# A change to a kernel

A Trainium2 kernel in raw Bass. Each change is traced through the code before it is run; then its result is given, and at the end why.

## The inputs

The reference program's inputs, by name, type and shape:

~~~text
x: float32 [32, 128, 128]
ctx_1024: float32 [32, 77, 128]
itok_BxS_1_4095: int32 [32, 128]
mask_BxS2_bk0: bool [32, 77]
g_xattn: float32 [4]
g_ffn: float32 [4]
L0_xattn_W_lin: float32 [256, 128]
L0_xattn_b_lin: float32 [128]
L0_xattn_W_gate: float32 [256, 128]
L0_xattn_b_gate: float32 [128]
L0_ffn_W_fc: float32 [512, 128]
L0_ffn_W_proj: float32 [128, 512]
L1_xattn_in_proj_weight: float32 [384, 128]
L1_xattn_in_proj_bias: float32 [384]
L1_xattn_out_w: float32 [128, 128]
L1_xattn_out_b: float32 [128]
L1_ffn_gate_w: float32 [8, 128]
L1_ffn_w1: float32 [8, 128, 256]
L1_ffn_w2: float32 [8, 256, 128]
L1_ffn_w3: float32 [8, 128, 256]
L2_xattn_rms_scale: float32 [128]
L2_xattn_q_w: float32 [4, 128, 32]
L2_xattn_kv_w: float32 [2, 1, 128, 32]
L2_xattn_out_w: float32 [4, 32, 128]
L2_ffn_W1: float32 [8, 128, 512]
L2_ffn_b1: float32 [8, 512]
L2_ffn_W2: float32 [8, 512, 128]
L2_ffn_b2: float32 [8, 128]
L2_ffn_Wg: float32 [128, 8]
L2_ffn_bg: float32 [8]
L3_xattn_Wq: float32 [128, 128]
L3_xattn_bq: float32 [128]
L3_xattn_Wk: float32 [128, 128]
L3_xattn_bk: float32 [128]
L3_xattn_Wv: float32 [128, 128]
L3_xattn_bv: float32 [128]
L3_xattn_Wo: float32 [128, 128]
L3_xattn_bo: float32 [128]
L3_ffn_Wg: float32 [8, 128]
L3_ffn_W1: float32 [8, 256, 128]
L3_ffn_W2: float32 [8, 128, 256]
L3_ffn_W3: float32 [8, 256, 128]
~~~

## The kernel

This version passes the check below. Parts that the changes do not touch are left out, as marked.

~~~python
from contextlib import ExitStack
import numpy as np
import concourse.bass as bass
from concourse import mybir
ALU = mybir.AluOpType
ACT = mybir.ActivationFunctionType
AX = mybir.AxisListType
F32 = mybir.dt.float32
BF16 = mybir.dt.bfloat16
F16 = mybir.dt.float16
I32 = mybir.dt.int32
U32 = mybir.dt.uint32
U8 = mybir.dt.uint8
P = 128
B, T, D = 32, 128, 128
S = 77
NT = B * T // P
# ... lines 18 to 20 left out
def cnt(value):
    return max(value, 0) if isinstance(value, int) else value
def span(n, size):
    return bass.ds(n * size, size)
# ... lines 25 to 27 left out
        self.two = self.v % 2
def pipeline(eng, units, lag, unroll, step):
    first, full = -(-(lag + unroll) // unroll), units // unroll
    def straight(t):
        step(lambda k: Unit(0, t - k, unroll) if 0 <= t - k < units else None)
    for t in range(first * unroll):
        straight(t)
    with eng.Fori(first, full) as i:
        for u in range(unroll):
            step(lambda k, u=u: Unit(i, u - k, unroll))
    for t in range(full * unroll, units + lag):
        straight(t)
# ... lines 40 to 52 left out
    def sb(self, name, shape, dtype=F32):
        return self.ctx.enter_context(self.nc.sbuf_tensor(f"{self.prefix}_{name}", shape, dtype))
# ... lines 55 to 107 left out
def rstd_block(nc, g, name, rms=False):
    with ExitStack() as ctx:
        m = Memory(nc, ctx, name)
        a, b = m.sb("a", [P, NT]), m.sb("b", [P, NT])
        shifted, rooted = m.sem("shifted"), m.sem("rooted")
# ... lines 113 to 118 left out
        def _(dve):
            ch = Chain(dve, shifted)
# ... lines 121 to 131 left out
            if rms:
# ... lines 133 to 139 left out
        def _(act):
            act.wait_ge(shifted, STEPS)
            act.activation(b[:, :], a[:, :], ACT.Sqrt).then_inc(rooted, 1)
            if rms:
                act.wait_ge(shifted, STEPS + 4)
# ... lines 145 to 172 left out
def l0_scores(nc, g, io, attn, sumsq, xn_all, xT_all):
    with ExitStack() as ctx:
# ... lines 175 to 183 left out
        normed, turned, copied, scored, tenthed, leaked, squared = (
            m.sem(k) for k in ("normed", "turned", "copied", "scored", "tenthed", "leaked", "squared"))
        block = ctx.enter_context(nc.Block())
        @block.sync
        def _(sp):
            def step(at):
                if k := at(0):
                    sp.wait_ge(scored, cnt(k.n - 3))
                    sp.dma_start(ctxT[:, k.v, :], io["ctxT"][bass.ds(k.n, 1), :, :].rearrange("a p s -> p (a s)")
                                 ).then_inc(ctx_in[k.v], 16)
            pipeline(sp, NT, 0, 4, step)
        @block.vector
        def _(dve):
# ... lines 197 to 205 left out
            pipeline(dve, NT, 3, 4, step)
        @block.tensor
        def _(pe):
            def step(at):
                if k := at(0):
                    pe.wait_ge(normed, k.n * 2 + 1)
                    pe.wait_ge(copied, cnt(k.n * 2 - 2))
                    pe.transpose(pT[k.two][:, 0:T], xn[:, k.two, :], g.ident[:, :]).then_inc(turned, 1)
                if k := at(1):
# ... lines 215 to 217 left out
                    pe.matmul(pS[k.two][0:S, 0:T], ctxT[:, k.v, :], xT[:, k.two, :],
                              start=True, stop=True).then_inc(scored, 1)
            pipeline(pe, NT, 3, 4, step)
        @block.scalar
        def _(act):
            def step(at):
                if k := at(0):
                    act.wait_ge(turned, k.n + 1)
                    act.wait_ge(scored, cnt(k.n - 1))
                    act.copy(xT[:, k.two, :], pT[k.two][:, 0:T]).then_inc(copied, 1)
                    act.copy(tile_of(xT_all, k.n), pT[k.two][:, 0:T]).then_inc(copied, 1)
                if k := at(1):
                    act.wait_ge(scored, k.n + 1)
# ... lines 231 to 237 left out
            pipeline(act, NT, 3, 4, step)
def l0_norms(nc, g, sumsq, root, nine):
    with ExitStack() as ctx:
        m = Memory(nc, ctx, "a0n")
        shifted, rooted = m.sem("shifted"), m.sem("rooted")
        block = ctx.enter_context(nc.Block())
        @block.vector
        def _(dve):
            ch = Chain(dve, shifted)
# ... lines 247 to 252 left out
        def _(act):
            act.wait_ge(shifted, 1)
            act.activation(root[:, :], sumsq[:, :], ACT.Sqrt).then_inc(rooted, 1)
def l0_mix(nc, g, io, attn, nine, xn_all, xT_all):
    with ExitStack() as ctx:
# ... lines 258 to 277 left out
        def _(sp):
# ... lines 279 to 284 left out
            pipeline(sp, NT, 0, 4, step)
# ... lines 286 to 289 left out
        def _(act):
            def step(at):
                if k := at(0):
# ... lines 293 to 300 left out
                    act.copy(xT[:, k.two, :], tile_of(xT_all, k.n)).then_inc(x_copied, 1)
                if k := at(1):
                    act.wait_ge(summed, k.n + 1)
                    act.wait_ge(ctx_part, cnt(k.n - 1))
                    act.copy(numT[:, k.two, :], pN[k.two][:, 0:T]).then_inc(num_copied, 1)
# ... lines 306 to 310 left out
            pipeline(act, NT, 4, 4, step)
        @block.tensor
        def _(pe):
# ... lines 314 to 332 left out
            pipeline(pe, NT, 4, 4, step)
        @block.vector
        def _(dve):
# ... lines 336 to 360 left out
            pipeline(dve, NT, 4, 4, step)
SPIKES = 5
def l0_feed_forward(nc, g, io):
    FC = 512 // P
    with ExitStack() as ctx:
# ... lines 366 to 377 left out
        def _(dve):
# ... lines 379 to 390 left out
                    for _ in range(1, SPIKES):
                        ch.link(dve.scalar_tensor_tensor(drive[:, :], before, 1.0, yy, ALU.is_gt, ALU.subtract))
                        ch.link(dve.scalar_tensor_tensor(mem[:, :], before, 0.9, drive[:, :], ALU.mult, ALU.subtract))
                        ch.link(dve.scalar_tensor_tensor(count[:, :], mem[:, :], 1.0, count[:, :], ALU.is_gt, ALU.add))
                        before = mem[:, :]
                    add_into_x(dve, g, ch, count[:, :], fifth[:, 0:1], k.n)
                    assert ch.n == K
            pipeline(dve, NT, 4, 4, step)
        @block.tensor
        def _(pe):
            pe.wait_ge(g.weights_in["L0f"], 16 * len(g.loads["L0f"]))
            def step(at):
                if k := at(1):
                    pe.wait_ge(copied, k.n + 1)
                    pe.wait_ge(relued, cnt(k.n - 1))
                    for c in range(FC):
                        mm = pe.matmul(pH[k.two][:, c * T:(c + 1) * T], g.w_fc[:, c * P:(c + 1) * P], xT[:, k.two, :],
                                       start=True, stop=True)
                    mm.then_inc(hidden, 1)
                if k := at(0):
                    pe.wait_ge(normed, k.n + 1)
                    pe.wait_ge(copied, cnt(k.n - 1))
                    pe.transpose(pT[k.two][:, 0:T], xn[:, k.two, :], g.ident[:, :]).then_inc(turned, 1)
                if k := at(3):
                    pe.wait_ge(squared, k.n + 1)
                    pe.wait_ge(y_copied, cnt(k.n - 1))
                    for c in range(FC):
                        mm = pe.matmul(pY[k.two][:, 0:D], sq[:, k.two, c * T:(c + 1) * T], g.w_proj[:, c, :],
                                       start=(c == 0), stop=(c == FC - 1))
                    mm.then_inc(projected, 1)
            pipeline(pe, NT, 4, 4, step)
        @block.scalar
        def _(act):
            def step(at):
                if k := at(1):
                    act.wait_ge(hidden, k.n + 1)
                    act.wait_ge(squared, cnt(k.n - 1))
                    act.activation(act1[:, k.two, :], pH[k.two][:, 0:FC * T], ACT.Relu).then_inc(relued, 1)
                if k := at(0):
                    act.wait_ge(turned, k.n + 1)
                    act.wait_ge(hidden, cnt(k.n - 1))
                    act.copy(xT[:, k.two, :], pT[k.two][:, 0:T]).then_inc(copied, 1)
                if k := at(3):
                    act.wait_ge(projected, k.n + 1)
                    act.wait_ge(spiked, cnt(k.n - 1) * K)
                    act.copy(y[:, k.two, :], pY[k.two][:, 0:D]).then_inc(y_copied, 1)
            pipeline(act, NT, 4, 4, step)
        @block.gpsimd
        def _(pool):
            def step(at):
                if k := at(2):
                    pool.wait_ge(relued, k.n + 1)
                    pool.wait_ge(projected, cnt(k.n - 1))
                    pool.tensor_tensor(sq[:, k.two, :], act1[:, k.two, :], act1[:, k.two, :], ALU.mult
                                       ).then_inc(squared, 1)
            pipeline(pool, NT, 4, 4, step)
MASK_FILL = -2.3819763e38
HIGH = 3.3e38
class Heads:
    def __init__(self, name, heads, wq, wk, wv, wo, load, gate, rope=None, rms=False, bq=None, bk=None, bv=None,
                 bo=None):
        self.name, self.heads, self.width = name, heads, D // heads
        self.wq, self.wk, self.wv, self.wo = wq, wk, wv, wo
        self.load, self.gate, self.rope, self.rms = load, gate, rope, rms
        self.bq, self.bk, self.bv, self.bo = bq, bk, bv, bo
        per = 512 // S
        self.banks = [(h, min(per, heads - h)) for h in range(0, heads, per)]
        self.chunks = -(-heads * PITCH // P)
        self.groups = [range(c, min(c + 4, self.chunks)) for c in range(0, self.chunks, 4)]
        self.blocks = len(self.groups)
PITCH = 80
PERIOD = 5
FIRST_HEAD = (0, 1, 3, 4, 5)
def attention(nc, g, io, a):
    H, W = a.heads, a.width
    SB = len(a.banks)
    with ExitStack() as ctx:
        m = Memory(nc, ctx, a.name)
# ... lines 469 to 475 stand in the diff
        nmax, total, over = m.sb("nmax", [P, 2, H]), m.sb("total", [P, 2, H]), m.sb("over", [P, 2, H])
        overx, overT, oT = m.sb("overx", [P, 2, D]), m.sb("overT", [P, 2, T]), m.sb("oT", [P, 2, T])
        pF, pQ, pO = m.ps("pF"), m.ps("pQ"), m.ps("pO")
        pS = m.ps("pS", (P, SB, 512))
        pE = [m.ps(f"pE{i}") for i in range(2)]
        ctx_in = [m.sem(f"ctx_in{i}") for i in range(4)]
        (cleared, wide_bias, bias_product, bias_steps, scaled, normed, turned, x_copied, q_made, q_steps, q_turned,
         q_copied, k_made, k_copied, spread, v_taken, scored, shifted, exped, summed, spread_over, over_turned,
         over_copied, roped, ceiled, v_spread, ex_turned, ex_copied, weighted, divided, projected, added, biased, ctx_normed, ctx_turned,
         ctx_copied) = (m.sem(k) for k in (
             "cleared", "wide_bias", "bias_product", "bias_steps", "scaled", "normed", "turned", "x_copied", "q_made",
             "q_steps", "q_turned", "q_copied", "k_made", "k_copied", "spread", "v_taken", "scored",
             "shifted", "exped", "summed", "spread_over", "over_turned", "over_copied", "roped", "ceiled", "v_spread", "ex_turned", "ex_copied",
# ... lines 489 to 495 stand in the diff
        if a.bo is not None:
            bv_wide, out_bias = m.sb("bv_wide", [P, P]), m.sb("out_bias", [P, D])
        SHIFT = 3 if a.rms else 2 * SB
        QSTEPS, QREADY = {None: (1, 1), "tables": (6, 5), "positions": (1, None)}[a.rope]
        ROPE = 4
        CLEARED = 3
        KC = 2 * T
        VC = KC + 2 * S if a.rms else T
        block = ctx.enter_context(nc.Block())
        def ex_heads(two):
            return ex[:, two, 0:H * PITCH].rearrange("p (h x) -> p h x", x=PITCH)[:, :, 0:S]
        def rows_of(slot, c):
            start = c * P % PITCH
            return ctxT[:, slot, :, :].rearrange("p a x -> p (a x)")[:, start:start + P]
        @block.sync
        def _(sp):
            def step(at):
                if k := at(0):
                    if a.rms:
                        sp.wait_ge(ctx_normed, cnt(k.n - 3))
                        sp.dma_start(ctxr[:, k.v, :], tile_rows(io["ctx"], k.n)).then_inc(ctx_in[k.v], 16)
                    else:
                        sp.wait_ge(q_made, cnt(k.n - 3))
                        sp.dma_start(ctxT[:, k.v, :, 0:S], tile_rows(io["ctxT"], k.n).unsqueeze(1).broadcast_to(
                            [P, 3, S])).then_inc(ctx_in[k.v], 16)
            sp.wait_ge(cleared, CLEARED)
            pipeline(sp, NT, 0, 4, step)
        @block.gpsimd
        def _(pool):
            for t in (vS, ex, ctxT):
                pool.memset(t[:], 0.0).then_inc(cleared, 1)
            if a.bo is not None:
                pool.wait_ge(bias_steps, 2)
            def rope(k):
                ch = Chain(pool, roped, k.n * ROPE)
                pool.wait_ge(q_steps, k.n * QSTEPS + QSTEPS)
                pool.wait_ge(q_turned, cnt(k.n - 1))
                pool.wait_ge(roped, k.n * ROPE)
                q0, q2 = (v.rearrange("p (h c f) -> p h c f", c=2, f=W // 2)
                          for v in (biased_q[:, k.two, :], swapped[:, :]))
                cos, sin = tile_of(g.cos_q, k.n), tile_of(g.sin_q, k.n)
                for half in range(2):
                    ch.mark(pool.tensor_tensor(
                        q2[:, :, half, :], q0[:, :, 1 - half, :],
                        wide(sin[:, half * W // 2:(half + 1) * W // 2], H), ALU.mult))
                ch.link(pool.tensor_tensor(qrow[:, k.two, :].rearrange("p (g f) -> p g f", f=W // 2),
                                           biased_q[:, k.two, :].rearrange("p (g f) -> p g f", f=W // 2),
                                           wide(cos, 2 * H), ALU.mult))
# ... lines 544 to 550 stand in the diff
                                       over[:, e.two, :].unsqueeze(2).broadcast_to([P, H, W]),
                                       g.ones[:, 0:D].rearrange("p (h w) -> p h w", h=H), ALU.mult
                                       ).then_inc(spread_over, 1)
                    if a.bo is not None:
                        pool.wait_ge(normed, e.n + 1)
                        pool.tensor_tensor(tile_of(g.x, e.n), tile_of(g.x, e.n), out_bias[:, :], ALU.add
                                           ).then_inc(biased, 1)
# ... lines 558 to 567 stand in the diff
                    else:
                        pool.wait_ge(k_copied, k.n + 1)
                    pool.wait_ge(scored, cnt(k.n - 1) * SB)
                    pool.tensor_tensor(kS[:, k.two, :, :], wide(kT[:, k.two, :], H), heads_mask(g, a),
# ... lines 572 to 584 stand in the diff
            if a.bo is not None:
                pe.wait_ge(wide_bias, 1)
                pe.matmul(pO[:, 0:D], bv_wide[:, :], a.wo, start=True, stop=True).then_inc(bias_product, 1)
                pe.wait_ge(bias_steps, 1)
            if a.rms:
                pe.wait_ge(scaled, 3)
            def turn(k, b):
                pe.wait_ge(ex_copied, cnt(k.n * a.blocks + b - 1))
                r = (k.two * a.blocks + b) % 2
                for j, c in enumerate(a.groups[b]):
                    t = pe.transpose(pE[r][:, j * T:(j + 1) * T], ex[:, k.two, c * P:(c + 1) * P], g.ident[:, :])
                t.then_inc(ex_turned, 1)
            def weigh(k, b):
                pe.wait_ge(ex_copied, k.n * a.blocks + b + 1)
# ... lines 599 to 605 stand in the diff
                for c in range(min(a.chunks, PERIOD)):
                    if a.rms:
                        t = pe.matmul(pQ[:, VC + c * W:VC + (c + 1) * W], rows_of(k.two, c), a.wv, start=True, stop=True)
                    else:
                        wv = a.wv.rearrange("p (g x) -> p g x", g=2)[:, :, W * FIRST_HEAD[c]:W * (FIRST_HEAD[c] + 3)]
                        t = pe.matmul(pQ[:, VC + c * 6 * W:VC + (c + 1) * 6 * W], rows_of(k.v, c), wv, start=True,
                                      stop=True)
                t.then_inc(q_made, 1)
            def q_and_k(k):
                pe.wait_ge(x_copied, k.n + 1)
                pe.wait_ge(v_taken, cnt(k.n))
                if a.rms:
                    pe.matmul(pQ[:, 0:T], a.wq[:, 0:D], xT[:, k.two, :], start=True, stop=True)
                    pe.matmul(pQ[:, T:2 * T], a.wq[:, D:2 * D], xT[:, k.two, :], start=True, stop=True)
                    pe.wait_ge(ctx_normed, k.n + 1)
                    pe.transpose(pF[:, 0:S], ctxn[:, k.two, :], g.ident[0:S, 0:S]).then_inc(ctx_turned, 1)
                    pe.wait_ge(ctx_copied, k.n + 1)
                    c = ctxT[:, k.two, 0, 0:S]
                    pe.matmul(pQ[:, KC:KC + S], a.wk[:, 0:D], c, start=True, stop=True)
                    pe.matmul(pQ[:, KC + S:KC + 2 * S], a.wk[:, D:2 * D], c, start=True, stop=True)
                    make_v(k)
                    return
                pe.wait_ge(ctx_in[k.v], k.round * 16 + 16)
                pe.matmul(pF[:, 0:S], a.wk, ctxT[:, k.v, 0, 0:S], start=True, stop=True).then_inc(k_made, 1)
                if a.rope == "positions":
                    pe.matmul(pQ[:, 0:D], xT[:, k.two, :], a.wq, start=True, stop=True)
                else:
# ... lines 633 to 639 stand in the diff
                        pe.wait_ge(q_steps, c.n * QSTEPS + QREADY)
                    else:
                        pe.wait_ge(q_copied, c.n + 1)
# ... lines 643 to 655 stand in the diff
                    pe.wait_ge(exped, e.n + 1)
                    turn(e, 0)
                if k:
                    q_and_k(k)
# ... lines 660 to 687 stand in the diff
                act.wait_ge(ex_turned, e.n * a.blocks + b + 1)
                act.wait_ge(weighted, cnt(e.n * a.blocks + b - 1))
                r = (e.two * a.blocks + b) % 2
# ... lines 691 to 697 stand in the diff
                    act.copy(xT[:, k.two, :], pF[:, 0:T]).then_inc(x_copied, 1)
                if e and not a.rms:
                    copy_heads(e, 0)
                if k and a.rms:
                    act.wait_ge(ctx_turned, k.n + 1)
                    act.wait_ge(q_made, cnt(k.n - 1))
                    act.copy(ctxT[:, k.two, :, 0:S], wide(pF[:, 0:S], 3)).then_inc(ctx_copied, 1)
                elif k:
                    act.wait_ge(k_made, k.n + 1)
# ... lines 707 to 727 stand in the diff
            dve.wait_ge(g.gates_done, 1)
            dve.wait_ge(cleared, CLEARED)
            gate = g.tanh_gate[:, a.gate:a.gate + 1]
            if a.bo is not None:
                dve.tensor_scalar(bv_wide[:, :], g.ones[:, 0:P], a.bv, None, ALU.mult).then_inc(wide_bias, 1)
                dve.wait_ge(bias_product, 1)
                ch = Chain(dve, bias_steps)
# ... lines 735 to 740 stand in the diff
                ch = Chain(dve, shifted, k.n * SHIFT)
                dve.wait_ge(scored, k.n * SB + 1)
                dve.wait_ge(ex_turned, cnt(k.n - 1) * a.blocks)
                if a.rms:
# ... lines 745 to 753 stand in the diff
                    return
                for j, (h, n) in enumerate(a.banks):
                    dve.wait_ge(scored, k.n * SB + j + 1)
                    ch.mark(dve.tensor_reduce(nmax[:, k.two, h:h + n],
                                              pS[:, j, 0:n * S].rearrange("p (h s) -> p h s", h=n), AX.X, ALU.max,
                                              negate=True))
                if between:
                    between()
                for j, (h, n) in enumerate(a.banks):
                    dve.wait_ge(shifted, k.n * SHIFT + j + 1)
                    ch.mark(dve.tensor_tensor(ex_heads(k.two)[:, h:h + n, :],
                                              pS[:, j, 0:n * S].rearrange("p (h s) -> p h s", h=n),
                                              nmax[:, k.two, h:h + n].unsqueeze(2).broadcast_to([P, n, S]), ALU.add))
                assert ch.n == SHIFT
            def take_q(k):
                ch = Chain(dve, q_steps, k.n * QSTEPS)
                dve.wait_ge(q_made, k.n + 1)
                if a.rope is None:
                    dve.wait_ge(scored, cnt(k.n - 1) * SB)
                    ch.mark(dve.tensor_scalar(qT[:, k.two, :], pQ[:, 0:T], a.bq, None, ALU.add))
                elif a.rope == "tables":
                    dve.wait_ge(scored, cnt(k.n - 1))
                    r1, r2, k1, k2 = rq[:, 0, :], rq[:, 1, :], rk[:, 0, :], rk[:, 1, :]
                    ch.mark(dve.tensor_tensor(r1, pQ[:, 0:T], g.rope_q[:, 0, :], ALU.mult))
                    ch.mark(dve.tensor_tensor(r2, pQ[:, T:2 * T], g.rope_q[:, 1, :], ALU.mult))
                    ch.mark(dve.tensor_tensor(k1, pQ[:, KC:KC + S], g.rope_k[:, 0, :], ALU.mult))
                    ch.link(dve.tensor_tensor(k2, pQ[:, KC + S:KC + 2 * S], g.rope_k[:, 1, :], ALU.mult))
                    ch.mark(dve.tensor_tensor(qT[:, k.two, :], r1, r2, ALU.add))
                    dve.wait_ge(spread, cnt(k.n - 1))
                    ch.mark(dve.tensor_tensor(kT[:, k.two, :], k1, k2, ALU.add))
                else:
                    dve.wait_ge(roped, cnt(k.n - 1) * ROPE)
                    ch.mark(dve.tensor_tensor(biased_q[:, k.two, :], pQ[:, 0:D], a.bq, ALU.add))
                assert ch.n == QSTEPS
            def take_v(k):
                C = a.chunks
                if a.rms:
# ... lines 791 to 803 stand in the diff
                        dve.wait_ge(biased, o.n + 1)
                    add_into_x(dve, g, Chain(dve, added, o.n * ADD_STEPS), pO[:, 0:D], gate, o.n)
                if k:
                    dve.wait_ge(turned, cnt(k.n - 1))
                    layer_norm(dve, g, xn[:, k.two, :], k.n).then_inc(normed, 1)
                    if a.rms:
                        dve.wait_ge(ctx_in[k.v], k.round * 16 + 16)
                        dve.wait_ge(ctx_turned, cnt(k.n - 1))
                        dve.tensor_scalar(ctxn[:, k.two, :], ctxr[:, k.v, :], g.ctx_rstd[:, bass.ds(k.n, 1)], None,
                                          ALU.mult).then_inc(ctx_normed, 1)
                if e:
                    dve.wait_ge(exped, e.n + 1)
                    dve.wait_ge(spread_over, cnt(e.n - 1))
                    dve.tensor_reduce(total[:, e.two, :], ex_heads(e.two), AX.X, ALU.add).then_inc(summed, 1)
                    dve.wait_ge(summed, e.n * 2 + 1)
                    dve.reciprocal(over[:, e.two, :], total[:, e.two, :]).then_inc(summed, 1)
                if c:
                    shift(c, add_in if o else None)
                elif o:
                    add_in()
                if k:
                    take_q(k)
                    take_v(k)
                if e:
                    dve.wait_ge(weighted, e.n * a.blocks + a.blocks)
# ... lines 829 to 835 stand in the diff
    return g.head_mask[a.heads].unsqueeze(2).broadcast_to([P, a.heads, S])
def tile_rows(ap, n):
    return ap[bass.ds(n, 1), :, :].rearrange("a p s -> p (a s)")
def ctx_rms(nc, g):
    with ExitStack() as ctx:
        m = Memory(nc, ctx, "cr")
        a, b = m.sb("a", [S, NT]), m.sb("b", [S, NT])
        shifted, rooted = m.sem("shifted"), m.sem("rooted")
        block = ctx.enter_context(nc.Block())
        @block.vector
        def _(dve):
            dve.wait_ge(g.weights_in["L2a"], 16 * len(g.loads["L2a"]))
            ch = Chain(dve, shifted)
            ch.mark(dve.tensor_scalar(a[:, :], g.ctx_sum2[:, :], 1.0 / D, 1e-6, ALU.mult, ALU.add))
            ch.mark(dve.tensor_scalar(g.rms_scale[:, :], g.rms_scale[:, :], 1.0, None, ALU.add))
            dve.wait_ge(rooted, 1)
            ch.mark(dve.reciprocal(g.ctx_rstd[:, :], b[:, :]))
        @block.scalar
        def _(act):
            act.wait_ge(shifted, 1)
            act.activation(b[:, :], a[:, :], ACT.Sqrt).then_inc(rooted, 1)
ROPE_BASE = 10000.0
TWO_PI = (6.28125, 0.0019350051879882812, 3.0199159819e-07)
NEAREST = 12582912.0
HALF_PI = 1.5707963267948966
def rope_angles(nc, g):
    F = 4
    with ExitStack() as ctx:
        m = Memory(nc, ctx, "ra")
        pos = m.sb("posf", [P, NT])
        ang, turns, low = m.sb("ang", [P, NT, F]), m.sb("turns", [P, NT, F]), m.sb("low", [P, NT, F])
        steps, waved = m.sem("steps"), m.sem("waved")
        READY = 11
        block = ctx.enter_context(nc.Block())
        @block.vector
        def _(dve):
            dve.wait_ge(g.weights_in["L3a"], 16 * len(g.loads["L3a"]))
            ch = Chain(dve, steps)
            ch.link(dve.tensor_scalar(pos[:, :], g.pos[:, :], 1.0, None, ALU.mult))
            for f in range(F):
                inverse = float(np.float32(1.0) / np.float32(ROPE_BASE) ** np.float32(2 * f / (2 * F)))
                last = dve.tensor_scalar(ang[:, :, f], pos[:, :], inverse, None, ALU.mult)
                (ch.mark if f < F - 1 else ch.link)(last)
            ch.link(dve.tensor_scalar(turns[:, :, :], ang[:, :, :], 1.0 / (2 * np.pi), NEAREST, ALU.mult, ALU.add))
            ch.link(dve.tensor_scalar(turns[:, :, :], turns[:, :, :], -NEAREST, None, ALU.add))
            for part in TWO_PI:
                ch.link(dve.scalar_tensor_tensor(ang[:, :, :], turns[:, :, :], -part, ang[:, :, :], ALU.mult, ALU.add))
            ch.link(dve.tensor_scalar(ang[:, :, :], ang[:, :, :], 3.1415925, -3.1415925, ALU.min, ALU.max))
            ch.link(dve.scalar_tensor_tensor(low[:, :, :], ang[:, :, :], -1.0, ang[:, :, :], ALU.mult, ALU.min))
            ch.mark(dve.tensor_scalar(low[:, :, :], low[:, :, :], HALF_PI, None, ALU.add))
            assert ch.n == READY + 2
            dve.wait_ge(waved, 2)
            ch.mark(dve.tensor_scalar(g.sin_q[:, :, 0:F], g.sin_q[:, :, F:2 * F], -1.0, None, ALU.mult))
        @block.scalar
        def _(act):
            act.wait_ge(steps, READY + 2)
            act.activation(g.sin_q[:, :, F:2 * F], ang[:, :, :], ACT.Sin).then_inc(waved, 1)
            act.activation(g.cos_q[:, :, :], low[:, :, :], ACT.Sin).then_inc(waved, 1)
class Mixture:
    def __init__(self, name, kind, choices, tiles, row, hidden, load, gate, wg, bg, w_up, w_down, b_up=None,
                 b_down=None):
        self.name, self.kind, self.choices, self.tiles, self.row = name, kind, choices, tiles, row
        self.hidden, self.load, self.gate = hidden, load, gate
        self.wg, self.bg, self.w_up, self.w_down, self.b_up, self.b_down = wg, bg, w_up, w_down, b_up, b_down
CHOICES = 2
TOP2_TILES = -(-(CHOICES * NT + E - 1) // 4) * 4
CAPACITY = B * T // E
CHOSEN_TILES = B * T // P
NOWHERE = 60000.0
def moe_front(nc, g, mix, rows, logits):
    with ExitStack() as ctx:
        m = Memory(nc, ctx, mix.name + "f")
        xn = m.sb("xn", [P, 4, D])
        xT = m.sb("xT", [P, 2, T])
        pT, pG = ([m.ps(f"{k}{i}") for i in range(2)] for k in ("pT", "pG"))
        stored = [m.sem(f"stored{i}") for i in range(4)]
        normed, turned, copied, scored, biased = (m.sem(k) for k in ("normed", "turned", "copied", "scored", "biased"))
        block = ctx.enter_context(nc.Block())
        @block.vector
        def _(dve):
# ... lines 916 to 919 left out
            def step(at):
# ... lines 921 to 924 left out
                if k := at(2):
                    dve.wait_ge(scored, k.n + 1)
                    dve.tensor_tensor(tile_of(logits, k.n), pG[k.two][:, 0:E], mix.bg, ALU.add).then_inc(biased, 1)
            pipeline(dve, NT, 3, 4, step)
        @block.tensor
        def _(pe):
            for name in ("moe", mix.load):
                pe.wait_ge(g.weights_in[name], 16 * len(g.loads[name]))
            def step(at):
                if k := at(1):
                    pe.wait_ge(copied, k.n + 1)
                    pe.wait_ge(biased, cnt(k.n - 1))
                    pe.matmul(pG[k.two][:, 0:E], xT[:, k.two, :], mix.wg, start=True, stop=True).then_inc(scored, 1)
                if k := at(0):
                    pe.wait_ge(normed, k.n + 1)
                    pe.wait_ge(copied, cnt(k.n - 1))
                    pe.transpose(pT[k.two][:, 0:T], xn[:, k.v, :], g.ident[:, :]).then_inc(turned, 1)
            pipeline(pe, NT, 3, 4, step)
        @block.scalar
        def _(act):
            def step(at):
                if k := at(0):
                    act.wait_ge(turned, k.n + 1)
                    act.wait_ge(scored, cnt(k.n - 1))
                    act.copy(xT[:, k.two, :], pT[k.two][:, 0:T]).then_inc(copied, 1)
            pipeline(act, NT, 3, 4, step)
        @block.sync
        def _(sp):
# ... lines 953 to 956 left out
            pipeline(sp, NT, 3, 4, step)
# ... lines 958 to 963 left out
def route_top2(nc, g, mix, logits, slots, weight, tile_expert, parity):
    with ExitStack() as ctx:
# ... lines 966 to 980 left out
        def _(dve):
# ... lines 982 to 984 left out
            if mix.kind == "softmax_first":
                ch.link(dve.tensor_reduce(row[:, :], logits[:, :, :], AX.X, ALU.max, negate=True))
                ch.link(dve.tensor_tensor(sc[:, :, :], logits[:, :, :], each_expert(row[:, :]), ALU.add))
                note("shifted")
# ... lines 989 to 1009 left out
            else:
                ch.link(dve.tensor_tensor(value[1][:, :], value[1][:, :], value[0][:, :], ALU.subtract))
                note("shifted")
# ... lines 1013 to 1046 left out
        def _(act):
            act.wait_ge(steps, marks["shifted"])
# ... lines 1049 to 1056 left out
def build_index(nc, g, mix, slots, index):
    C, N = mix.choices, mix.tiles
    own = mix.kind == "experts_choose"
    reach = N // E if own else N
    with ExitStack() as ctx:
# ... lines 1062 to 1077 left out
        def _(dve):
# ... lines 1079 to 1096 left out
            pipeline(dve, NT, 0, 4, step)
# ... lines 1098 to 1100 left out
        def _(pe):
            pe.wait_ge(cleared, 1)
            pe.matmul(pI[:, 0:N], zero[:, :], zero[:, 0:N], start=True, stop=True)
            def step(at):
                k = at(0)
                pe.wait_ge(made, k.n * K + K)
                for c in range(C):
                    to = slice(c * reach, (c + 1) * reach) if own else slice(0, N)
                    mm = pe.matmul(pI[:, to], columns[:, k.two, c, :], value[:, k.two, c, :], start=False, stop=True,
                                   skip_group_check=True)
                mm.then_inc(placed, 1)
            pipeline(pe, NT, 0, 4, step)
def choose_tokens(nc, g, mix, logits, slots, weight, rows):
    H2, R2 = 2, NT // 2
    with ExitStack() as ctx:
# ... lines 1116 to 1134 left out
        def _(dve):
# ... lines 1136 to 1147 left out
            ch.link(dve.tensor_scalar(diag[:, :], g.ident[0:E, 0:E], best8[:, :], None, ALU.mult))
            product("best")
            ch.link(dve.tensor_tensor(shift[:, :, :], logits[:, :, :], each_tile(pM[:, 0:E]), ALU.subtract))
            marks["shifted"] = ch.n
# ... lines 1152 to 1219 left out
        def _(act):
            act.wait_ge(steps, marks["shifted"])
            act.activation(shift[:, :, :], shift[:, :, :], ACT.Exp).then_inc(exped, 1)
        @block.tensor
        def _(pe):
# ... lines 1225 to 1231 left out
            for h in range(H2):
                pe.transpose(pL[:, h * P:(h + 1) * P], logits[:, h * R2:(h + 1) * R2, :].rearrange("p n e -> p (n e)"),
                             g.ident[:, :])
            pe.transpose(pM[0:E, 0:P], best[:, :], g.ident[:, :]).then_inc(counted, 1)
# ... lines 1236 to 1251 left out
            for h in range(H2):
                t = pe.transpose(pL[:, h * P:(h + 1) * P], run[:, h, :], g.ident[:, :])
# ... lines 1254 to 1261 left out
def run_experts(nc, g, mix, rows, index, tile_expert, parity, results):
    N, R, FH = mix.tiles, mix.row, mix.hidden
    HC = FH // P
    gelu, chosen = mix.kind == "logits_first", mix.kind == "experts_choose"
    with ExitStack() as ctx:
# ... lines 1267 to 1281 left out
        if chosen:
            to, share, noted = m.sb("to", [P, 4], U32), m.sb("share", [P, 4]), m.sem("noted")
# ... lines 1284 to 1291 left out
        def _(pool):
# ... lines 1293 to 1296 left out
            def step(at):
# ... lines 1298 to 1311 left out
                if chosen and (k := at(7)):
# ... lines 1313 to 1319 left out
                    pool.indirect_dma_start(results, bass.IndirectOffsetOnAxis(ap=to[:, k.v:k.v + 1], axis=0),
                                            y[:, k.v, :], None, compute_op=ALU.add).then_inc(y_out[k.v], 16)
            pipeline(pool, N, 8, 4, step)
# ... lines 1323 to 1326 left out
        def _(sp):
# ... lines 1328 to 1334 left out
            pipeline(sp, N, 8, 4, step)
# ... lines 1336 to 1338 left out
        def _(pe):
            def step(at):
# ... lines 1341 to 1346 left out
                if k := at(3):
                    pe.wait_ge(xg_in[k.v], k.round * 16 + 16)
                    pe.wait_ge(x_copied, cnt(k.n - 1))
                    pe.transpose(pX[k.two][:, 0:P], xg[:, k.v, 0:D], g.ident[:, :]).then_inc(turned, 1)
                if k := at(5 + gelu):
                    pe.wait_ge(gates, k.n * GATE + GATE)
                    pe.wait_ge(h_copied, cnt(k.n - 1))
                    for c in range(HC):
                        t = pe.transpose(pH[k.two][:, c * P:(c + 1) * P], gated[:, k.two, c * P:(c + 1) * P],
                                         g.ident[:, :])
# ... lines 1357 to 1365 left out
            pipeline(pe, N, 8, 4, step)
        @block.scalar
        def _(act):
            def step(at):
                if k := at(3):
                    act.wait_ge(turned, k.n + 1)
                    act.wait_ge(upped, cnt(k.n - 1))
                    act.copy(xT[:, k.two, :], pX[k.two][:, 0:P]).then_inc(x_copied, 1)
                if k := at(5 + gelu):
                    act.wait_ge(h_turned, k.n + 1)
                    act.wait_ge(downed, cnt(k.n - 1))
                    act.copy(hT[:, k.two, :], pH[k.two][:, 0:FH]).then_inc(h_copied, 1)
# ... lines 1378 to 1386 left out
            pipeline(act, N, 8, 4, step)
        @block.vector
        def _(dve):
            def step(at):
# ... lines 1391 to 1424 left out
                if k := at(6 + gelu):
# ... lines 1426 to 1432 left out
                    elif chosen:
# ... lines 1434 to 1436 left out
                        ch.mark(dve.tensor_scalar(to[:, k.v:k.v + 1], index[:, bass.ds(k.n, 1)], 1.0, None, ALU.mult))
                    else:
                        ch.mark(dve.tensor_scalar(y[:, k.v, :], pY[k.two][:, 0:D], 1.0, None, ALU.mult))
            pipeline(dve, N, 8, 4, step)
def combine_top2(nc, g, mix, results, slots, weight):
    C = CHOICES
    with ExitStack() as ctx:
# ... lines 1444 to 1452 left out
        def _(pool):
# ... lines 1454 to 1465 left out
            pipeline(pool, NT, 3, 4, step)
        @block.vector
        def _(dve):
# ... lines 1469 to 1480 left out
            pipeline(dve, NT, 3, 4, step)
def mixture(nc, g, mix, rows, results):
    C, N = mix.choices, mix.tiles
# ... lines 1484 to 1501 left out
def build(nc, io, out):
    with ExitStack() as ctx:
# ... lines 1504 to 1511 left out
        g.ident = m.sb("ident", [P, P])
# ... lines 1513 to 1527 left out
        g.up16, g.before, g.ones16 = m.sb("up16", [P, P], F16), m.sb("before", [P, P], BF16), m.sb("ones16", [P, P], BF16)
# ... lines 1529 to 1538 left out
        g.mask8 = mask_words[:, :].bitcast(U8)
# ... lines 1540 to 1542 left out
        w = {
            "start": [(g.ident[:, :], io["ident"]), (g.gates[:, 0:4], row_bcast(io["g_xattn"])),
# ... lines 1545 to 1580 left out
        heads2 = Heads("a2", 4, w2[:, 0:2 * D], w2[:, 2 * D:4 * D], w2[:, 4 * D:4 * D + 32], w2[:, 4 * D + 32:],
                       "L2a", 2, rope="tables", rms=True)
        heads3 = Heads("a3", 16, w3[:, 0:D], w3[:, D:2 * D], w3[:, 2 * D:3 * D], w3[:, 3 * D:], "L3a", 3,
                       rope="positions", bq=b3[:, 2:2 + D], bk=b3[:, 0:1], bv=b3[:, 1:2], bo=b3[:, 2 + D:])
        blocks = [
# ... lines 1586 to 1589 left out
            lambda: (rstd_block(nc, g, "r4", rms=True), ctx_rms(nc, g), attention(nc, g, io, heads2)),
# ... lines 1591 to 1596 left out
        for b in (BLOCKS or range(8)):
            blocks[b]()
# ... lines 1599 to 1607 left out
def kernel(**inputs):
# ... lines 1609 to 1620 left out
    def rope(positions):
        angle = positions.astype(np.float32)[None, :] / timescale[part % 16][:, None]
# ... lines 1623 to 1626 left out
    def chunks(v):
        return v.reshape(E, -1, P, D).transpose(2, 0, 1, 3).reshape(P, -1)
    at = np.arange(P)
# ... lines 1630 to 1635 left out
    arrays = {
        "own": own.reshape(P, -1).astype(np.float32),
        "own_of3": np.repeat(own_of3, 8, axis=2).reshape(P, -1).astype(np.float32),
        "up1": beside(np.concatenate([a["L1_ffn_w1"], a["L1_ffn_w3"]], axis=2)), "down1": chunks(a["L1_ffn_w2"]),
        "up3": beside(np.concatenate([a["L3_ffn_W1"], a["L3_ffn_W3"]], axis=1).transpose(0, 2, 1)),
        "down3": chunks(a["L3_ffn_W2"].transpose(0, 2, 1)),
        "up2": beside(a["L2_ffn_W1"]), "down2": chunks(a["L2_ffn_W2"]),
# ... lines 1643 to 1656 left out
        "ident": np.eye(P, dtype=np.float32),
# ... lines 1658 to 1664 left out
        "rope_q": rope(np.arange(S, S + T)), "rope_k": rope(np.arange(S)),
# ... lines 1666 to 1680 left out
~~~

## The check

Each version is built for the chip and then run in the instruction-level simulator with its race detector on. The run must end, and the outputs must be finite and agree with the reference within bounds. A version can fail by a data race, a semaphore race, a deadlock, NaN or inf, wrong values, a read of memory that it has not written, or a refusal by the build. The simulator fills memory that was never written with NaN and refuses most reads of bytes that still belong to an earlier tile. The race detector takes semaphore waits and drains, with what follows from them, as order. Queue order serves between TensorE's matmuls and transposes, except in the row-tile case below; on another engine it does not order a compute instruction's write after an earlier compute instruction's read, whatever the distance. It also counts as data races, when nothing orders them, two engines on one PSUM bank and 32-partition quadrant, reads included; two matmuls from different row tiles of one tiling mode into one bank and quadrant; and two Pool instructions in which different Q7 cores both read or both write the same 16 partitions, the cores being counted from each operand's start partition. A wait on an engine's compute instruction covers its earlier compute instructions. Most reads of SBUF or PSUM bytes last written under another tensor's name are refused, padding included.

## Change 1, to the kernel above

~~~diff
--- before.py
+++ after.py
@@ -469,7 +469,7 @@
         xn, xT = m.sb("xn", [P, 2, D]), m.sb("xT", [P, 2, T])
         qT, kT = m.sb("qT", [P, 2, T]), m.sb("kT", [P, 2, S])
         kS = m.sb("kS", [P, 2, H, S])
-        vS = m.sb("vS", [P, 2, a.chunks * D])
+        vS = m.sb("vS", [P, 4, a.chunks * D])
         ctxT = m.sb("ctxT", [P, 4, 3, PITCH])
         ex = m.sb("ex", [P, 2, a.chunks * P])
         exT = m.sb("exT", [P, 2, 4 * T])
@@ -489,7 +489,7 @@
              "weighted", "divided", "projected", "added", "biased", "ctx_normed", "ctx_turned", "ctx_copied"))
         if a.rms:
             ctxr, ctxn = m.sb("ctxr", [S, 4, D]), m.sb("ctxn", [S, 2, D])
-            ceiling, v_one = m.sb("ceiling", [P, 2, S]), m.sb("v_one", [P, 2, a.chunks * W])
+            ceiling, v_one = m.sb("ceiling", [P, NT * S]), m.sb("v_one", [P, 2, a.chunks * W])
             rq, rk = m.sb("rq", [P, 2, T]), m.sb("rk", [P, 2, S])
         if a.rope == "positions":
             qrow, biased_q, swapped = m.sb("qrow", [P, 2, D]), m.sb("biased_q", [P, 2, D]), m.sb("swapped", [P, D])
@@ -544,7 +544,7 @@
                 ch.mark(pool.tensor_tensor(qrow[:, k.two, :], qrow[:, k.two, :], swapped[:, :], ALU.add))
                 assert ch.n == ROPE
             def step(at):
-                if e := at(2):
+                if e := at(3):
                     pool.wait_ge(summed, e.n * 2 + 2)
                     pool.wait_ge(over_turned, cnt(e.n - 1))
                     pool.tensor_tensor(overx[:, e.two, :].rearrange("p (h w) -> p h w", h=H),
@@ -558,10 +558,6 @@
                 k = at(0)
                 if k and a.rope == "positions":
                     rope(k)
-                if k and a.rms:
-                    pool.wait_ge(shifted, cnt(k.n - 1) * SHIFT)
-                    pool.tensor_scalar(ceiling[:, k.two, :], g.mask8[:, span(k.n, S)], HIGH, MASK_FILL, ALU.mult,
-                                       ALU.add).then_inc(ceiled, 1)
                 if k:
                     if a.rms:
                         pool.wait_ge(q_steps, k.n * QSTEPS + QSTEPS)
@@ -572,13 +568,13 @@
                                        ALU.mult).then_inc(spread, 1)
                 if k and a.rms:
                     pool.wait_ge(v_taken, k.n + 1)
-                    pool.wait_ge(weighted, cnt(k.n - 1) * a.blocks)
+                    pool.wait_ge(weighted, cnt(k.n - 3) * a.blocks)
                     shape = [P, a.chunks, H, W]
-                    pool.tensor_tensor(vS[:, k.two, :].rearrange("p (c h w) -> p c h w", h=H, w=W),
+                    pool.tensor_tensor(vS[:, k.v, :].rearrange("p (c h w) -> p c h w", h=H, w=W),
                                        v_one[:, k.two, :].rearrange("p (c w) -> p c w", w=W).unsqueeze(2
                                                                                                    ).broadcast_to(shape),
                                        g.own_head.unsqueeze(3).broadcast_to(shape), ALU.mult).then_inc(v_spread, 1)
-            pipeline(pool, NT, 3, 4, step)
+            pipeline(pool, NT, 4, 4, step)
         @block.tensor
         def _(pe):
             pe.wait_ge(g.weights_in[a.load], 16 * len(g.loads[a.load]))
@@ -599,7 +595,7 @@
                 r = (k.two * a.blocks + b) % 2
                 for j, c in enumerate(a.groups[b]):
                     start = c * D - (0 if a.rms else W * (FIRST_HEAD[c % PERIOD] + c // PERIOD * H // 2))
-                    t = pe.matmul(pO[:, 0:T], vS[:, k.two, start:start + D], exT[:, r, j * T:(j + 1) * T],
+                    t = pe.matmul(pO[:, 0:T], vS[:, k.v, start:start + D], exT[:, r, j * T:(j + 1) * T],
                                   start=(c == 0), stop=(c == a.chunks - 1))
                 t.then_inc(weighted, 1)
             def make_v(k):
@@ -633,7 +629,7 @@
                     pe.matmul(pQ[:, 0:T], a.wq, xT[:, k.two, :], start=True, stop=True)
                 make_v(k)
             def step(at):
-                k, c, e, o = at(0), at(1), at(2), at(3)
+                k, r, c, e, o = (at(lag) for lag in range(5))
                 if c:
                     pe.wait_ge(spread, c.n + 1)
                     if QREADY:
@@ -643,13 +639,15 @@
                     pe.wait_ge(shifted, c.n * SHIFT)
                     for j, (h, n) in enumerate(a.banks):
                         pe.matmul(pS[:, j, 0:n * S], qT[:, c.two, :],
-                                      kS[:, c.two, h:h + n, :].rearrange("p h s -> p (h s)"), start=True, stop=True
-                                      ).then_inc(scored, 1)
+                                  kS[:, c.two, h:h + n, :].rearrange("p h s -> p (h s)"), start=True, stop=True
+                                  ).then_inc(scored, 1)
                 if o:
                     pe.wait_ge(divided, o.n + 1)
                     pe.matmul(pO[:, 0:D], oT[:, o.two, :], a.wo, start=True, stop=True).then_inc(projected, 1)
                 if k:
-                    pe.wait_ge(over_copied, cnt(k.n - 2))
+                    pe.wait_ge(over_copied, cnt(k.n - 3))
+                    if a.rope == "positions":
+                        pe.wait_ge(q_copied, cnt(k.n - 1))
                     pe.wait_ge(normed, k.n + 1)
                     pe.transpose(pF[:, 0:T], xn[:, k.two, :], g.ident[:, :]).then_inc(turned, 1)
                 if e:
@@ -660,28 +658,28 @@
                 if e:
                     if a.blocks > 1:
                         turn(e, 1)
+                    pe.wait_ge(spread_over, e.n + 1)
+                    if k:
+                        pe.wait_ge(ctx_copied if a.rms else k_copied, k.n + 1)
+                    else:
+                        pe.wait_ge(over_copied, e.n)
+                        if a.rope == "positions":
+                            pe.wait_ge(q_copied, min(e.n + 2, NT))
+                    pe.transpose(pF[:, 0:T], overx[:, e.two, :], g.ident[:, :]).then_inc(over_turned, 1)
                     pe.wait_ge(v_spread if a.rms else v_taken, e.n + 1)
                     pe.wait_ge(added, e.n * ADD_STEPS)
                     for b in range(a.blocks):
                         weigh(e, b)
                         if b + 2 < a.blocks:
                             turn(e, b + 2)
-                if k and a.rope == "positions":
-                    pe.wait_ge(roped, k.n * ROPE + ROPE)
-                    pe.wait_ge(k_copied, k.n + 1)
-                    pe.transpose(pF[:, 0:T], qrow[:, k.two, :], g.ident[:, :]).then_inc(q_turned, 1)
-                if e:
-                    pe.wait_ge(spread_over, e.n + 1)
-                    if not k:
-                        pe.wait_ge(over_copied, cnt(e.n))
-                    elif a.rope == "positions":
-                        pe.wait_ge(q_copied, k.n + 1)
-                    elif a.rms:
-                        pe.wait_ge(ctx_copied, k.n + 1)
-                    else:
+                if r and a.rope == "positions":
+                    pe.wait_ge(roped, r.n * ROPE + ROPE)
+                    if e:
+                        pe.wait_ge(over_copied, e.n + 1)
+                    elif k:
                         pe.wait_ge(k_copied, k.n + 1)
-                    pe.transpose(pF[:, 0:T], overx[:, e.two, :], g.ident[:, :]).then_inc(over_turned, 1)
-            pipeline(pe, NT, 3, 4, step)
+                    pe.transpose(pF[:, 0:T], qrow[:, r.two, :], g.ident[:, :]).then_inc(q_turned, 1)
+            pipeline(pe, NT, 4, 4, step)
         @block.scalar
         def _(act):
             def copy_heads(e, b):
@@ -691,7 +689,7 @@
                 n = len(a.groups[b]) * T
                 act.copy(exT[:, r, 0:n], pE[r][:, 0:n]).then_inc(ex_copied, 1)
             def step(at):
-                k, c, e = at(0), at(1), at(2)
+                k, r, c, e = (at(lag) for lag in range(4))
                 if k:
                     act.wait_ge(turned, k.n + 1)
                     act.wait_ge(q_made, cnt(k.n - 1))
@@ -707,21 +705,21 @@
                     act.wait_ge(spread, cnt(k.n - 1))
                     act.activation(kT[:, k.two, :], pF[:, 0:S], ACT.Identity, bias=a.bk).then_inc(k_copied, 1)
                 if e:
-                    for b in range(0 if a.rms else 1, a.blocks):
-                        copy_heads(e, b)
-                if k and a.rope == "positions":
-                    act.wait_ge(q_turned, k.n + 1)
-                    act.wait_ge(scored, cnt(k.n - 1) * SB)
-                    act.copy(qT[:, k.two, :], pF[:, 0:T]).then_inc(q_copied, 1)
-                if e:
+                    copy_heads(e, 0 if a.rms else 1)
                     act.wait_ge(over_turned, e.n + 1)
                     act.wait_ge(divided, cnt(e.n - 1))
                     act.copy(overT[:, e.two, :], pF[:, 0:T]).then_inc(over_copied, 1)
+                    for b in range(2, a.blocks):
+                        copy_heads(e, b)
+                if r and a.rope == "positions":
+                    act.wait_ge(q_turned, r.n + 1)
+                    act.wait_ge(scored, cnt(r.n - 1) * SB)
+                    act.copy(qT[:, r.two, :], pF[:, 0:T]).then_inc(q_copied, 1)
                 if c:
                     act.wait_ge(shifted, c.n * SHIFT + SHIFT)
                     e1 = ex_heads(c.two)
                     act.activation(e1, e1, ACT.Exp, scale=float(W) ** -0.5).then_inc(exped, 1)
-            pipeline(act, NT, 3, 4, step)
+            pipeline(act, NT, 4, 4, step)
         @block.vector
         def _(dve):
             dve.wait_ge(g.weights_in[a.load], 16 * len(g.loads[a.load]))
@@ -735,6 +733,8 @@
                 ch.link(dve.tensor_tensor(out_bias[:, :], pO[:, 0:D], a.bo, ALU.add))
                 ch.mark(dve.tensor_scalar(out_bias[:, :], out_bias[:, :], gate, None, ALU.mult))
             if a.rms:
+                dve.tensor_scalar(ceiling[:, :], g.mask8, HIGH, MASK_FILL, ALU.mult, ALU.add).then_inc(ceiled, 1)
+                dve.wait_ge(ceiled, 1)
                 for w in (a.wq, a.wk, a.wv):
                     dve.tensor_scalar(w, w, g.rms_scale[:, 0:1], None, ALU.mult).then_inc(scaled, 1)
             def shift(k, between):
@@ -745,9 +745,8 @@
                     e1 = ex_heads(k.two)
                     if between:
                         between()
-                    dve.wait_ge(ceiled, k.n + 1)
                     ch.link(dve.tensor_tensor(e1, pS[:, 0, 0:H * S].rearrange("p (h s) -> p h s", h=H),
-                                              wide(ceiling[:, k.two, :], H), ALU.min))
+                                              wide(ceiling[:, span(k.n, S)], H), ALU.min))
                     ch.link(dve.tensor_reduce(nmax[:, k.two, :], e1, AX.X, ALU.max, negate=True))
                     ch.mark(dve.tensor_tensor(e1, e1, nmax[:, k.two, :].unsqueeze(2).broadcast_to([P, H, S]), ALU.add))
                     assert ch.n == SHIFT
@@ -791,13 +790,13 @@
                     dve.wait_ge(v_spread, cnt(k.n - 1))
                     dve.tensor_scalar(v_one[:, k.two, :], pQ[:, VC:VC + C * W], 1.0, None, ALU.mult).then_inc(v_taken, 1)
                 else:
-                    dve.wait_ge(weighted, cnt(k.n - 1) * a.blocks)
+                    dve.wait_ge(weighted, cnt(k.n - 3) * a.blocks)
                     v = pQ[:, VC:VC + C * 3 * W].rearrange("p (c g w) -> p g c w", g=2, w=3 * W)
-                    to = vS[:, k.two, :].rearrange("p (g c x) -> p g c x", g=2, x=D)[:, :, :, 0:3 * W]
+                    to = vS[:, k.v, :].rearrange("p (g c x) -> p g c x", g=2, x=D)[:, :, :, 0:3 * W]
                     own = g.own_head_of3.unsqueeze(1).broadcast_to([P, 2, PERIOD, 3 * W])
                     dve.tensor_tensor(to, v, own, ALU.mult).then_inc(v_taken, 1)
             def step(at):
-                k, c, e, o = at(0), at(1), at(2), at(3)
+                k, c, e, o = at(0), at(2), at(3), at(4)
                 def add_in():
                     dve.wait_ge(projected, o.n + 1)
                     if a.bo is not None:
@@ -829,7 +828,7 @@
                     dve.wait_ge(over_copied, e.n + 1)
                     dve.wait_ge(projected, cnt(e.n - 1))
                     dve.tensor_tensor(oT[:, e.two, :], pO[:, 0:T], overT[:, e.two, :], ALU.mult).then_inc(divided, 1)
-            pipeline(dve, NT, 3, 4, step)
+            pipeline(dve, NT, 4, 4, step)
 def wide(ap, heads):
     return ap.unsqueeze(1).broadcast_to([ap.shape[0], heads, ap.shape[1]])
 def heads_mask(g, a):
~~~

### Trace

1. Hunks in order.
 - vS goes from 2 to 4 slots. `ceiling` goes from [P,2,S] to [P,NT*S].
 - Pool: `e` moves to at(3), the ceiling op with its `shifted` wait goes, vS uses k.v with `weighted` cnt(k.n-3), and the lag is 4.
 - PE: weigh reads vS[k.v]. The stages become k,r,c,e,o = 0..4. The waits before the x transpose into pF become `over_copied` cnt(k.n-3), plus `q_copied` cnt(k.n-1) for positions. The overx transpose moves earlier and the qrow transpose moves to r.
 - ACT: stages k,r,c,e, with the over copy moved ahead of blocks 2 and up, and the q copy moved to r.
 - DVE: one ceiling op up front (`ceiled` 1), shift reads span(k.n,S), take_v uses cnt(k.n-3), and c,e,o become 2,3,4.

2. vS with four slots. The writer of unit k reuses the slot of k-4 and waits `weighted >= (k-3)*blocks`, so units 0..k-4 are weighed. At k=4 the wait is 1*blocks, which is unit 0. Unit k-4 is weighed in PE step k-1, so the wait can be met. The clearing memset covers `vS[:]` whole, and DVE waits for `cleared`. Closed.

3. Ceiling. `dve.tensor_scalar(ceiling[:, :], g.mask8, HIGH, MASK_FILL, ...)` reads the U8 view per partition; both immediates are fp32. The `ceiled` wait of 1 follows, so the later reads in shift are ordered by it. Unit 31 reads columns 2387..2463 of 2464. The removed Pool block held the `shifted` wait that protected only the old ceiling slots. `ceiling` grows to 9856 bytes; the total cannot be formed from the printed lines. The layout of `mask_words` is left out, but the old code indexed it by the same span.

4. kS, qT and kT with two slots. Pool at unit k waits `scored >= (k-1)*SB`, so unit k-2 is scored. That scoring stands first in PE step k, as c=k-2. PE needs `spread` c.n+1 from Pool step k-2 and, for positions, `q_copied` c.n+1 from ACT step k-1. No cycle. For r, qT[r.two] was last read by the scoring of r-2, and ACT waits `scored >= (r-1)*SB`. Closed. ex[c.two] is rewritten in shift(c) after `ex_turned >= (c-1)*blocks`, meaning unit c-2 was turned in an earlier step. Closed.

5. qrow and biased_q. Pool rope(k) waits `q_turned >= k-1`; unit k-2 is turned in PE step k-1. DVE rewrites biased_q[k.two] after `roped >= (k-1)*4`. Closed.

6. Deadlock, middle step t=12 for positions: k=12, r=11, c=9, e=9 is at(3), with c=10 at(2) and o=8. The labels are therefore k=12, r=11, c=10, e=9, o=8.
 - PE scores 10, projects 8 (divided by DVE step 11), transposes x12, turns (9,0), runs q_and_k(12), turns (9,1), and transposes overx 9 after `k_copied` 13. ACT makes 13 after `k_made` 13 and `spread` 11.
 - ACT then does copy_heads(9,1), over copy 9, and blocks 2 and up. turn(9,2) needs only `ex_copied` of block 1 and below.
 - The last piece is the qrow transpose of 11, after `over_copied` 10.
 - weigh(9) needs `added` for units up to 8, which DVE does inside shift(10), after scored 10 and projected 8. No cycle.

7. Tail. At t=32, k is None and e=29: PE waits `over_copied` 29 and `q_copied` min(31,32)=31; unit 30 was turned in step 31. At t=33, e=30 waits 32, and unit 31 was turned as r in step 32. Met.

8. pF is one bank shared by the x transpose, the K product (in the rms layer the ctxn transpose instead), overx and qrow. The question is whether every PE write follows the ACT read of the previous content. In the steady state, step t-1 ends with qrow of t-2, and x(t) waits `q_copied >= t-1`, which covers it. Without positions it ends with overx t-4, and `over_copied >= t-3` covers that. Inside a step, overx waits for `k_copied`, and x to K is covered by `x_copied`. The steady state closes.

9. First trips, positions (heads3 is `rope="positions"`, rms False).
 - PE step 0: x(0) to pF, `x_copied` 1, then `pe.matmul(pF[:, 0:S], a.wk, ...)` with `k_made` 1, then the q and V products. r and e are None, so nothing else touches pF and no `k_copied` wait is issued.
 - ACT step 0 reads pF: `act.activation(kT[:, k.two, :], pF[:, 0:S], ACT.Identity, bias=a.bk).then_inc(k_copied, 1)`.
 - PE step 1: c is None (at(2)), so `pe.wait_ge(spread, c.n + 1)` is not issued. o is None.
 - The x transpose of unit 1 waits `over_copied >= cnt(-2)=0`, `q_copied >= cnt(0)=0` and `normed >= 2`, then writes pF[:, 0:T].

10. Can `normed` 2 carry the order? DVE step 0 normalises unit 0, then take_q(0) waits `q_made` 1 and `roped` 0, and take_v(0) waits `weighted` 0. Step 1 then waits `turned` 0 before the norm of unit 1. `q_made` comes from PE. None of these depends on ACT having read pF for K. PE's own last wait from ACT is `x_copied` 1, whose increment precedes the K activation on ACT. A wait on that increment does not cover a later instruction. The body of `layer_norm` is left out, but its printed call passes only `dve`, `g`, the xn slice and `k.n`, and `k_copied` is local to attention.

11. In the version before, c was at(1). Step 1 therefore scored unit 0 after `spread` 1 (itself after `k_copied` 1), and also after `q_copied` 1. Moving c to at(2) drops that edge while the pipeline fills. The straight prologue covers 8 steps, so these counts are plain integers.

12. Other fill steps. For positions, step 1 has r=0 and k=1, and the qrow transpose waits `k_copied` 2, so step 2 is ordered through `q_copied` 1. For rope None, any such layer lacks the edge at step 2 too (only `spread` 1 is waited, while the K product in pF is unit 1's), and at step 3. The rms layer waits `ctx_copied` k.n+1 inside q_and_k, so it is ordered.

13. Weighing. The PE transpose of x(1) into pF and the ACT read of the K product of unit 0 have no path of waits between them. They touch the same bytes in the same bank and quadrants. The Trainium skill's PSUM page says that TensorE writing while ScalarE reads one bank and quadrant is a collision, to be guarded by a semaphore. The missing edge does not depend on timing, so the race detector should report it, possibly already in an earlier rope None layer. No deadlock or bad index was found ahead of it. The forecast is a data race on pF in the first steps.

Verdict before the run: it fails with a data race (chance of passing: 4 in 100).

### Result

The version failed with a data race.

~~~text
PsumBankConflict: PSUM bank conflict (core 0): PE WRITE(a1_pF) and the earlier Activation READ(a1_pF) both use PSUM bank 0, partitions 0-31, and nothing orders them: the earlier instruction is Activation instruction #423 and engine PE is only synchronized with Activation instructions through #422.
Prior Instruction I-3909 : ACT Activation wait:S[a1_spread]>=0 out=[dt.float32@a1_kT_set:[[154, 128], [1, 77]]] in=[dt.float32@a1_pF_set:[[512, 128], [1, 77]], dt.float32@g_b_l1_set+1:[[131, 128], [1, 1]], 1, 0] func=ActivationFunctionType.Identity  update:S[a1_k_copied]++1
Current Instruction I-3198 :  PE Matmult wait:S[a1_normed]>=2 out=[dt.float32@a1_pF_set:[[512, 128], [1, 128]]] in=[dt.float32@g_ident_set:[[128, 128], [1, 128]], dt.float32@a1_xn_set+128:[[256, 128], [1, 128]]] start_tensor_calc=True stop_tensor_calc=True is_transpose=True tile_size=(128, 128) tile_position=(0, 0)  update:S[a1_turned]++1
~~~

## Trying a fix

Step 10 found it; step 12 adds rope None. PE I-3198 (`a1_normed` 2, x of unit 1) overwrites `pF` while Activation #423, the unit 0 K copy, is unordered; PE is covered through #422. The repair must order every non-rms x transpose after the previous unit's `k_copied`.

~~~diff
--- before.py
+++ after.py
@@ -647,4 +647,6 @@
                 if k:
                     pe.wait_ge(over_copied, cnt(k.n - 3))
+                    if not a.rms:
+                        pe.wait_ge(k_copied, k.n)
                     if a.rope == "positions":
                         pe.wait_ge(q_copied, cnt(k.n - 1))
~~~

Before x of unit k, `k_copied` k covers the K read of unit k-1, in the fill steps too. ACT makes it from `k_made` k and `spread` k-2, both reachable without PE step k, so no cycle appears. The next increment needs `k_made` k+1, after the wait. The rms layer keeps `ctx_copied`. No tensor grows. The remaining risk is an ordering fault in left-out lines or in later layers, which the stop in a1 hid. Chance of passing: 88 in 100.

The patched version passed the check.

The run confirms the added wait through every layer; no run tested its effect per fill step, and the patched version was not run on a chip. The patch cures the fault. The shared `pF` already demands this order, so no part of the change is given up; only an unsafe overlap goes. The rms layer needs no second mend, since `ctx_copied` k+1 is awaited inside `q_and_k`.

## Why change 1 failed

The deciding rule is that a wait on an engine's compute instruction covers that engine's compute instructions up to the one it names, not a later one; it comes from the check's text. Before the change `spread`, waited for by the scoring at `at(1)`, carried the edge.

A chip could be harmed too, if the two instructions overlap in time: the Trainium skill's PSUM page says such a collision gives the read wrong data. Even without a collision, ACT could read x(1) instead of the K product.

The trace in hindsight. The forecast of a data race was right, by the right cause. Steps 9 to 11 decided it, worked on the positions layer `a3`; the run stopped at the same pair already in `a1`, as step 13 allowed. The further gaps that step 12 names at steps 2 and 3 without rope are real by the code, but no run showed them alone; the patched version's wait of `k.n` covers them.

Step 6 is false twice. "c=9" is 10, corrected there at once. "turn(9,2) needs only `ex_copied` of block 1 and below": the wait is 9*blocks+1, so block 0 only.

Step 3 left the layout of `mask_words` open, and step 10 rested partly on the unseen body of `layer_norm`.

To carry over. When a change moves a stage later in a software pipeline whose stages share a buffer or a PSUM bank, trace the fill steps where that stage is absent, and check that each write there is still ordered after the last read, directly or through other waits, without the waits that stage carried.
